# A change to a kernel

A Trainium2 kernel in raw Bass. Each change is traced through the code before it is run; then its result is given, and at the end why.

## The inputs

From the reference program:

~~~python
kernel_name = 'mk_gnn_preln_d4_gnn_r8_c3aec7'
~~~

The reference program's inputs, by name, type and shape:

~~~text
x: float32 [1250, 512]
src: int32 [20000]
dst: int32 [20000]
edge_type_2: int32 [20000]
node_vec1: float32 [1250, 1]
L0_gnn_f_w1: float32 [64, 16]
L0_gnn_f_b1: float32 [16]
L0_gnn_f_w2: float32 [16, 16]
L0_gnn_f_b2: float32 [16]
L0_gnn_s1_w: float32 [4, 16, 512]
L0_gnn_s1_b: float32 [4, 512]
L0_gnn_b1_w: float32 [4, 16, 512]
L0_gnn_b1_b: float32 [4, 512]
L0_gnn_wq: float32 [4, 512, 512]
L0_gnn_bq: float32 [4, 512]
L0_gnn_wk: float32 [4, 512, 512]
L0_gnn_bk: float32 [4, 512]
L0_gnn_wv: float32 [4, 512, 512]
L0_gnn_bv: float32 [4, 512]
L0_gnn_wo: float32 [4, 512, 512]
L0_gnn_bo: float32 [4, 512]
L0_gnn_s2_w: float32 [4, 16, 512]
L0_gnn_s2_b: float32 [4, 512]
L0_gnn_b2_w: float32 [4, 16, 512]
L0_gnn_b2_b: float32 [4, 512]
L0_gnn_m_w1: float32 [4, 512, 512]
L0_gnn_m_b1: float32 [4, 512]
L0_gnn_m_w2: float32 [4, 512, 512]
L0_gnn_m_b2: float32 [4, 512]
L1_gnn_wc: float32 [512, 512]
L1_gnn_wn: float32 [512, 512]
L1_gnn_bias: float32 [512]
L2_gnn_basis1: float32 [30, 512, 512]
L2_gnn_att1: float32 [2, 30]
L2_gnn_gate_w1: float32 [2, 512, 1]
L2_gnn_root1: float32 [512, 512]
L2_gnn_bias1: float32 [512]
L2_gnn_basis2: float32 [30, 512, 512]
L2_gnn_att2: float32 [2, 30]
L2_gnn_gate_w2: float32 [2, 512, 1]
L2_gnn_root2: float32 [512, 512]
L2_gnn_bias2: float32 [512]
L3_gnn_label: int32 [1]
L3_gnn_W1_l: float32 [512, 512]
L3_gnn_W1_r: float32 [512, 512]
L3_gnn_b1: float32 [512]
L3_gnn_W2_l: float32 [512, 512]
L3_gnn_W2_r: float32 [512, 512]
L3_gnn_b2: float32 [512]
~~~

## The kernel

This version passes the check below. Parts that the changes do not touch are left out, as marked.

~~~python
from contextlib import ExitStack
import numpy as np
import concourse.bass as bass
from concourse import mybir
F32, F32R, F16, BF16 = mybir.dt.float32, mybir.dt.float32r, mybir.dt.float16, mybir.dt.bfloat16
I32 = mybir.dt.int32
ALU, ACT, AX = mybir.AluOpType, mybir.ActivationFunctionType, mybir.AxisListType
N, D, E = 1250, 512, 20000
P = 125
T = N // P
KD = D // 128
HEADS, BLOCKS, BASES = 4, 4, 30
DH = D // HEADS
COND, FREQS = 16, 32
# ... lines 15 to 20 stand in the diff
QUARTER = 314
HALF = 2 * QUARTER
HALVES = (0, N - HALF)
COLS = ((0, 418), (418, 416), (834, 416))
WIDE = ((0, 512), (512, 512), (1024, 226))
EPS = 1e-5
BIG = 1.0e30
# ... lines 28 to 31 left out
        self.slot, self.full, self.reuse, self.emptied = slot, full, reuse, emptied
# ... lines 33 to 98 left out
        self.n, self.slot, self.kind, self.h, self.j, self.before = n, n % 2, kind, h, j, before
def plan_scores():
    out, last = [], [None, None]
    def add(kind, h, j):
        s = Score(len(out), kind, h, j, last[len(out) % 2])
        last[s.slot] = s
# ... lines 105 to 116 left out
def build(nc, a, out):
    stack = ExitStack()
    with stack:
        def sem(name):
            return stack.enter_context(nc.semaphore(name))
# ... lines 122 to 128 stand in the diff
        big = sb("big", [128, T * D], F32)
# ... lines 130 to 136 stand in the diff
        mv = sb("mv", [P, T, 2], F32)
        var = sb("var", [P, T], F32)
        rstd = sb("rstd", [P, T], F32)
        nmr = sb("nmr", [P, T], F32)
        mhalf = sb("mhalf", [P, T], F32)
# ... lines 142 to 147 stand in the diff
        def in_quarters(rows):
            return rows.rearrange("p (b n) -> p b n", n=QUARTER)
        def lin_ps(job, parts, n, c0=0):
            return ps[0:parts, 3072 + 512 * job.slot + c0:3072 + 512 * job.slot + c0 + n]
# ... lines 152 to 155 left out
        def scale_ps(t):
            return ps[0:P, (t % 2) * 1024:(t % 2) * 1024 + D]
        def turn_ps(t):
            return ps[:, (t % 2) * 1024 + 512:(t % 2) * 1024 + 1024].rearrange("p (k n) -> p k n", k=KD)
        lin_full = sem("lin_full")
# ... lines 161 to 167 stand in the diff
        slot_hot_ready = sem("slot_hot_ready")
        row_hot_ready = sem("row_hot_ready")
        edge_placed = sem("edge_placed")
        carry_ready = sem("carry_ready")
        onehot_ready = sem("onehot_ready")
# ... lines 173 to 185 stand in the diff
        silu_ready = sem("silu_ready")
        zexp_ready = sem("zexp_ready")
# ... lines 188 to 211 left out
        xbias_done = sem("xbias_done")
        out_done = sem("out_done")
# ... lines 214 to 220 stand in the diff
        fb1 = sk("fb1", [COND, 1], F32)
        fb2 = sk("fb2", [128, 1], F32)
        freq = sk("freq", [2 * FREQS, 1], F32)
        quarter = sk("quarter", [2 * FREQS, 1], F32)
# ... lines 225 to 229 left out
        zexp = hidT[0:COND, 1, :]
        silu = hidT[0:COND, 2, :]
# ... lines 232 to 246 stand in the diff
        etyp = sa("etyp", [P, EC], I32)
# ... lines 248 to 254 stand in the diff
        src1 = sa("src1", [P, EC], F32)
        dst1 = sa("dst1", [P, EC], F32)
        cnt = sa("cnt", [P, BUCKETS], F32)
# ... lines 258 to 262 left out
        base = sa("base", [P, BUCKETS], F32)
# ... lines 264 to 268 left out
        ic = sa("ic", [P, EC], I32)
        slot_row = sa("slot_row", [P, EC], F32)
        slot_col = sa("slot_col", [P, EC], F32)
        gi = sa("gi", [128, GROUPS + 1], F32)
# ... lines 273 to 281 stand in the diff
        sl = sb_in(att)
        qk_hi = sl("qk_hi", [128, 2, 2, N], F32R)
        qk_lo = sl("qk_lo", [128, 2, 2, N], F32R)
        prob = sl("prob", [P, 3, HALF], F32)
        pacc = sl("pacc", [P, N], F32)
        oT = sl("oT", [128, N], F32)
        xn = pacc[:, 0:2 * D].rearrange("p (s d) -> p s d", d=D)
# ... lines 289 to 302 stand in the diff
        so = sb_in(post)
        pieces = so("pieces", [P, 2, T, D], F32R)
        counts_r = so("counts_r", [P, 2, T, P], F32R)
        ct2 = so("ct2", [P, T, N], F16)
        agg = so("agg", [P, T, D], F32)
        ring = [so(f"basis{s}", [128, D], F32) for s in range(3)]
        py = so("py", [P, 2, D], F32)
        att_w = big[:, KD * N:KD * N + 4 * BASES].rearrange("p (a r b) -> p a r b", a=2, r=2)
# ... lines 311 to 314 left out
        post.close()
        mixed = [[big[:, r * KD * D:(r + 1) * KD * D].rearrange("p (k n) -> p k n", n=D) for r in range(2)],
                 [w[0], w[1]]]
        post_in = sem("post_in")
# ... lines 319 to 324 stand in the diff
        row_ready = sem("row_ready")
        first_piece = sem("first_piece")
# ... lines 327 to 338 left out
        def _(sp):
            for dst_, name in ((esrc, "src"), (edst, "dst"), (etyp, "edge_type_2")):
                sp.dma_start(dst_[:], a[name].rearrange("(p c) -> p c", c=EC)).then_inc(edges_in, 16)
            sp.dma_start(x[:], a["x"].rearrange("(t p) d -> p t d", p=P)).then_inc(pre_in, 16)
            for dst_, name in ((fw1, "L0_gnn_f_w1"), (fw2, "fw2_stack"), (fb1, "f_b1"), (fb2, "fb2_stack")):
# ... lines 344 to 360 stand in the diff
            sp.dma_start(stage, a["cw1"][0]).then_inc(stage_in, 16)
            with sp.Fori(0, BLOCKS) as i:
# ... lines 363 to 371 left out
                sp.wait_ge(lin_full, g["v"][-1].full)
                load(0, "wo", i)
                sp.wait_ge(lin_full, g["proj"][HEADS - 1][-1].full)
                load(1, "m_w1", i)
                load(2, "m_w2", i)
                sp.wait_ge(lin_full, g["out"][HEADS - 1][-1].full)
# ... lines 378 to 380 left out
                sp.wait_ge(lin_full, g["up"][-1].full)
                load(1, "wq", i + 1)
                sp.wait_ge(lin_full, g["down"][-1].full)
# ... lines 384 to 392 left out
            sp.dma_start(big[:, KD * N:KD * N + 4 * BASES], a["att"].partition_broadcast(128)).then_inc(att_in, 16)
# ... lines 394 to 404 left out
            sp.wait_ge(out_done, 16 * T)
        @block.gpsimd
# ... lines 407 to 414 stand in the diff
            nc.gpsimd.memset(tri[:], 1.0)
            nc.gpsimd.memset(ones_sq[:], 1.0)
            nc.gpsimd.memset(ident[:], 0.0)
            nc.gpsimd.memset(ident16[:], 0.0)
            nc.gpsimd.memset(mhalf[:], -0.5)
            nc.gpsimd.memset(ones_f[:], 1.0)
# ... lines 421 to 428 stand in the diff
            for half in range(2):
                rows = slice(half * FREQS, (half + 1) * FREQS)
                nc.gpsimd.drain()
                nc.gpsimd.iota(freq[rows, :], pattern=[[0, 1]], base=1, channel_multiplier=1,
                               allow_small_or_imprecise_dtypes=True)
                nc.gpsimd.memset(quarter[rows, :], 0.25 * half)
            nc.gpsimd.drain()
            nc.gpsimd.affine_select(out=tri[:], in_=tri[:], compare_op=ALU.is_gt, fill=0.0, base=0,
                                    pattern=[[1, P]], channel_multiplier=-1)
            nc.gpsimd.affine_select(out=ident[:], in_=ident[:], compare_op=ALU.not_equal, fill=1.0, base=0,
                                    pattern=[[-1, 128]], channel_multiplier=1)
# ... lines 440 to 458 stand in the diff
            def stack_matrices(ln, loads):
                pool.wait_ge(stage_in, loads)
                mine = cw[:, 2 * ln:2 * ln + 2, :]
                nc.gpsimd.tensor_tensor(mine, stage, zcol[:].unsqueeze(1).to_broadcast([128, 2, D]), ALU.add)
# ... lines 463 to 468 left out
            with pool.Fori(0, BLOCKS) as i:
                for half in range(2):
                    pool.wait_ge(var_ready, at(i, 2, 2 + half))
# ... lines 472 to 475 left out
                    pool.wait_ge(xn_ready, at(i, 2 * T, T * (half + 1)))
# ... lines 477 to 483 left out
                    for h in range(HEADS):
                        for j in range(2 * T):
                            n = h * 2 * T + j
                            c0 = HALF * (j // T)
                            nn = HALVES[j // T] + HALF - c0
# ... lines 489 to 492 left out
                            if j % T == 0:
                                nc.gpsimd.tensor_tensor(pacc[:, c0:c0 + nn], prob[:, n % 3, p0:p0 + nn],
                                                        zcol[0:P, :].to_broadcast([P, nn]), ALU.add).then_inc(psum_done, 1)
# ... lines 496 to 501 left out
            g = plan_post(walk)
# ... lines 503 to 509 stand in the diff
                nc.gpsimd.tensor_tensor(rstd[:], var[:], mhalf[:], ALU.pow).then_inc(rstd_ready, 1)
            def add_bias(rows, row, read):
                pool.wait_ge(row_ready, read)
                nc.gpsimd.tensor_tensor(x[:], x[:], rows[:, row:row + 1, :].to_broadcast([P, T, D]),
                                        ALU.add).then_inc(pbias_done, 1)
            def late_load(dst_, src_, job, signal):
                pool.wait_ge(lin_full, job.full)
                nc.gpsimd.dma_start(dst_, src_).then_inc(signal, 16)
            def matrix(name):
                return a[name].rearrange("(k p) n -> p k n", p=128)
            def count_rows(d):
# ... lines 521 to 532 stand in the diff
            pool.wait_ge(rows3_in, 32)
            add_bias(brow, 2, 4 * T)
            late_load(w[0][:], matrix("W2_r"), g["sage", 0][-1], pw_in)
        @block.vector
        def _(dve):
            V = nc.vector
            def statistics(count, summed=False):
# ... lines 540 to 549 left out
                V.scalar_tensor_tensor(out=nmr[:], in0=mv[:, :, 0], scalar=-1.0, in1=rstd[:],
                                       op0=ALU.mult, op1=ALU.mult).then_inc(norm_ready, 1)
# ... lines 552 to 558 stand in the diff
            V.drain()
            V.tensor_tensor(ge, key[:].unsqueeze(1).to_broadcast([P, BUCKETS + 1, EC]),
                            thr[:].unsqueeze(2).to_broadcast([P, BUCKETS + 1, EC]), ALU.is_ge)
# ... lines 562 to 573 left out
            dve.wait_ge(lin_full, jt.full)
            V.tensor_scalar(toti[:], lin_ps(jt, 128, BUCKETS), float(GROUP - 1), None,
                            ALU.add).then_inc(lin_empty[jt.slot], 1)
            V.tensor_copy(base[:], lin_ps(jb, P, BUCKETS)).then_inc(lin_empty[jb.slot], 1)
# ... lines 578 to 608 left out
            for c in range(EC):
# ... lines 610 to 613 left out
                V.tensor_scalar(slot_hot[:, c % 4, 1, :], col_iota[0:P, 0:SLOTS], slot_col[:, c:c + 1], dst1[:, c:c + 1],
                                ALU.is_equal, ALU.mult).then_inc(slot_hot_ready, 1)
            V.tensor_tensor(gcmp[:], egr[:].unsqueeze(1).to_broadcast([128, GROUPS + 1, BUCKETS]),
                            gi[:].unsqueeze(2).to_broadcast([128, GROUPS + 1, BUCKETS]), ALU.is_le)
# ... lines 618 to 629 stand in the diff
                dve.wait_ge(phase_ready, 16)
                V.tensor_scalar(turns, noise, freq[:], 1.0 / 16.0, ALU.mult, ALU.mult)
# ... lines 632 to 649 left out
            def cond_low(n):
                (c0, nn), job = COLS[n], cj[n]
                dve.wait_ge(cond_hi, n + 1)
                V.scalar_tensor_tensor(out=condS[64:128, c0:c0 + nn],
                                       in0=ps[64:128, 3072 + 512 * job.slot:3072 + 512 * job.slot + nn],
                                       scalar=fb2[64:128, :], in1=condS[64:128, c0:c0 + nn].bitcast(F32),
                                       op0=ALU.add, op1=ALU.subtract).then_inc(lin_empty[job.slot], 1)
            dve.wait_ge(edge_placed, EC)
# ... lines 658 to 689 stand in the diff
            V.tensor_copy(ident_r[:, 0:P], ident[0:P, 0:P])
# ... lines 691 to 693 left out
            with dve.Fori(0, BLOCKS) as i:
                walk.enter(i, LIN_PER_BLOCK)
                g = plan_block(walk)
                def scale_rows(ln):
                    for t in range(T):
# ... lines 699 to 703 left out
                        V.scalar_tensor_tensor(out=y[:, t % 2, :], in0=scale_ps(t), scalar=1.0, in1=xn[:, t % 2, :],
                                               op0=ALU.add, op1=ALU.mult).then_inc(scaled_ready, 1)
                statistics(at(i, 2, 2), True)
                scale_rows(0)
                def low_parts(h):
                    for n, job in enumerate(g["proj"][h]):
                        which, (c0, nn) = n // 3, COLS[n % 3]
                        dve.wait_ge(hi_ready, at(i, 6 * HEADS, 6 * h + n + 1))
                        V.scalar_tensor_tensor(out=qk_lo[:, h % 2, which, c0:c0 + nn], in0=lin_ps(job, 128, nn),
                                               scalar=bcol[:, which, h:h + 1],
                                               in1=qk_hi[:, h % 2, which, c0:c0 + nn].bitcast(F32),
                                               op0=ALU.add, op1=ALU.subtract).then_inc(lin_empty[job.slot], 1)
                def masked_max(h, j):
# ... lines 717 to 720 left out
                    V.tensor_tensor_reduce(out=score_ps(s.slot), in0=score_ps(s.slot), in1=in_quarters(mneg[:, t, c0:c0 + HALF]),
                                           scale=1.0, scalar=-BIG, op0=ALU.add, op1=ALU.max,
# ... lines 723 to 738 left out
                for h in range(HEADS):
                    for j in range(2 * T):
                        n = h * 2 * T + j
                        t, c0, nn = j % T, HALVES[j // T], HALF
# ... lines 743 to 778 left out
            def mix(n):
                for _ in range(2 * n):
# ... lines 781 to 784 left out
                    for r in range(2):
                        acc = mixed[layer][r][:, k, :]
                        scale = att_w[:, layer, r, b:b + 1]
# ... lines 788 to 868 left out
            for t in range(T):
                job = g["mean3", 0][t]
                dve.wait_ge(lin_full, job.full)
                V.scalar_tensor_tensor(out=agg[:, t, :], in0=lin_ps(job, P, D), scalar=per_node[:, t:t + 1],
                                       in1=brow[:, 0, :], op0=ALU.mult, op1=ALU.add).then_inc(lin_empty[job.slot], 1)
                V.drain()
                job = g["self3", 0][t]
                add_to(agg, t, job).then_inc(lin_empty[job.slot], 1)
# ... lines 877 to 887 left out
        def _(act):
            A = nc.scalar
# ... lines 890 to 892 left out
            cj = [walk.take() for _ in range(3)]
# ... lines 894 to 901 stand in the diff
                        A.activation(x[:, t, :], x[:, t, :], ACT.Relu, bias=nmr[:, t:t + 1], scale=rstd[:, t:t + 1]).then_inc(x0_ready, 1)
                    act.wait_ge(emb_ready, 1)
                    A.activation(emb, turns, ACT.Sin, scale=6.2831850)
                    A.drain().then_inc(emb_ready, 1)
                if g == PREP[1]:
                    for (c0, nn), job in zip(COLS, hj):
                        act.wait_ge(lin_full, job.full)
                        A.activation(z[:, c0:c0 + nn], lin_ps(job, COND, nn), ACT.Identity, bias=fb1[:]).then_inc(lin_empty[job.slot], 1)
                    A.drain()
                    A.activation(zexp, z, ACT.Exp, scale=-1.0).then_inc(zexp_ready, 1)
                if g in COND_AT:
                    (c0, nn), job = COLS[COND_AT.index(g)], cj[COND_AT.index(g)]
                    act.wait_ge(lin_full, job.full)
# ... lines 915 to 931 stand in the diff
                def norm(ln, count):
                    act.wait_ge(norm_ready, count)
                    for t in range(T + 1):
                        if t < T:
                            if t >= 2:
                                act.wait_ge(scaled_ready, at(i, 2 * T, ln * T + t - 1))
                            A.activation(xn[:, t % 2, :], x[:, t, :], ACT.Identity, bias=nmr[:, t:t + 1],
                                         scale=rstd[:, t:t + 1]).then_inc(xn_ready, 1)
                        if t:
                            act.wait_ge(turn_full, at(i, 2 * T, ln * T + t))
                            A.activation(yT[:, :, (t - 1) * P:t * P], turn_ps(t - 1)[:, :, 0:P], ACT.Copy).then_inc(turned_ready, 1)
                norm(0, at(i, 2, 2))
                act.wait_ge(blkc_in, at(i, 32, 32))
                def high_parts(h):
                    for n, job in enumerate(g["proj"][h]):
                        which, (c0, nn) = n // 3, COLS[n % 3]
                        act.wait_ge(lin_full, job.full)
                        A.activation(qk_hi[:, h % 2, which, c0:c0 + nn], lin_ps(job, 128, nn), ACT.Identity,
                                     bias=bcol[:, which, h:h + 1]).then_inc(hi_ready, 1)
                def max_row(h):
# ... lines 952 to 958 stand in the diff
                    act.wait_ge(pv_done, at(i, EXPS, h * 2 * T + (half + 1) * T))
                    if h == 0 and half == 0:
# ... lines 961 to 963 left out
                    A.activation(in_quarters(oT[:, HALVES[half]:HALVES[half] + HALF]), o_halves, ACT.Copy).then_inc(o_copied, 1)
# ... lines 965 to 967 left out
                for h in range(HEADS):
                    for j in range(2 * T):
# ... lines 970 to 974 left out
                        A.activation(in_quarters(prob[:, n % 3, :]), score_ps(s.slot), ACT.Exp, scale=DH ** -0.5).then_inc(exp_done, 1)
# ... lines 976 to 983 left out
                for n, job in enumerate(g["up"]):
                    k, (c0, nn) = n // 3, COLS[n % 3]
                    act.wait_ge(lin_full, job.full)
# ... lines 987 to 991 left out
            def turned(jobs, src_, func, to, ready=None, first=None, scaled=True):
                for t in range(T + 1):
                    if t < T:
# ... lines 995 to 998 left out
                        if scaled:
                            A.activation(py[:, t % 2, :], src_[:, t, :], func, bias=nmr[:, t:t + 1],
                                         scale=rstd[:, t:t + 1]).then_inc(row_ready, 1)
                        else:
                            A.activation(py[:, t % 2, :], src_[:, t, :], func).then_inc(row_ready, 1)
                    if t:
                        job = jobs[t - 1]
                        act.wait_ge(lin_full, job.full)
                        A.activation(to[:, :, (t - 1) * P:t * P],
                                     lin_ps(job, 128, KD * P).rearrange("p (k n) -> p k n", k=KD),
                                     ACT.Copy).then_inc(lin_empty[job.slot], 1)
            converted = []
            def convert_counts(counts, gathers, tiles):
                for t in tiles:
                    n = len(converted)
                    if n >= 2:
                        act.wait_ge(lin_full, converted[n - 2].full)
                    A.activation(counts_r[:, n % 2, :, :], counts[:, :, t * P:(t + 1) * P], ACT.Copy).then_inc(counts_ready, 1)
                    converted.append(gathers[t])
            def high_parts_and_counts(jobs, counts, gathers, scale=None):
                convert_counts(counts, gathers, range(2))
                for t, job in enumerate(jobs):
                    act.wait_ge(lin_full, job.full)
                    A.activation(pieces[:, 0, t, :], lin_ps(job, P, D), ACT.Copy,
                                 scale=1.0 if scale is None else scale(t)).then_inc(first_piece, 1)
                convert_counts(counts, gathers, range(2, T))
            def gate_logits(layer):
                job = g["gate", layer]
                act.wait_ge(lin_full, job.full)
                A.activation(gate[:].rearrange("p t r -> p (t r)"), lin_ps(job, P, 2 * T), ACT.Exp,
                             scale=-1.0).then_inc(lin_empty[job.slot], 1)
                A.drain().then_inc(gate_exp, 1)
                act.wait_ge(gate_ready, layer + 1)
            act.wait_ge(norm_ready, 10)
            turned(g["norm1"], x, ACT.Relu, yT)
            high_parts_and_counts(g["beta1"], ct, g["mean1"])
# ... lines 1035 to 1042 stand in the diff
            gate_logits(1)
            for r, counts in ((0, ct), (1, ct2)):
# ... lines 1045 to 1051 stand in the diff
        @block.tensor
        def _(pe):
            mm = nc.tensor.matmul
            walk = Walk()
            def reuse(job):
# ... lines 1057 to 1063 stand in the diff
            hj = [walk.take() for _ in range(3)]
            cj = [walk.take() for _ in range(3)]
            for c in range(EC):
                pe.wait_ge(row_hot_ready, c + 1)
                pe.wait_ge(slot_hot_ready, c + 1)
                mm(o_ps[:, 0:2 * SLOTS], row_hot[:, c % 4, :], slot_hot[:, c % 4, :, :].rearrange("p a s -> p (a s)"),
                   start=(c == 0), stop=(c == EC - 1)).then_inc(edge_placed, 1)
            for g in range(GROUPS):
                if g >= 2:
                    pe.wait_ge(run_ready, g - 1)
                for j in range(STEPS):
# ... lines 1075 to 1081 stand in the diff
                    pe.wait_ge(carry_ready, g)
                    pe.wait_ge(run_ready, g)
                    for c0, nn in WIDE:
                        last = mm(ps[0:P, (g % 2) * 1536 + c0:(g % 2) * 1536 + c0 + nn], carry[:, g % 2, :],
                                  run[:, (g - 1) % RUNS, c0:c0 + nn], start=False, stop=True)
                    last.then_inc(group_full, 1)
                if g == PREP[1]:
                    pe.wait_ge(pre_in, 80)
                    pe.wait_ge(emb_ready, 2)
                    for (c0, nn), job in zip(COLS, hj):
                        reuse(job)
                        mm(lin_ps(job, COND, nn), fw1[:], emb[:, c0:c0 + nn], start=True, stop=True).then_inc(lin_full, 1)
                if g in COND_AT:
# ... lines 1095 to 1097 left out
                    mm(lin_ps(job, 128, nn), fw2[:], silu[:, c0:c0 + nn], start=True, stop=True).then_inc(lin_full, 1)
            pe.wait_ge(run_ready, GROUPS)
            for s in range(T):
# ... lines 1101 to 1103 left out
                for t in range(T):
# ... lines 1105 to 1107 left out
                    last = nc.tensor.transpose(dst_ps[:, c0:c0 + P], ct[:, t, s * P:(s + 1) * P], ident16[:])
                last.then_inc(crow_ps_full, 1)
            pe.wait_ge(crow_copied, T)
            def row_product(job, lhs, t, weight):
                reuse(job)
                for k in range(KD):
                    last = mm(lin_ps(job, P, D), lhs[:, k, t * P:(t + 1) * P], weight[:, k, :],
                              start=(k == 0), stop=(k == KD - 1))
                last.then_inc(lin_full, 1)
            def col_product(job, lhs, chunk, weight, m):
                c0, nn = COLS[chunk]
                reuse(job)
                for k in range(KD):
                    last = mm(lin_ps(job, 128, nn), weight[:, k, m * 128:(m + 1) * 128], lhs[:, k, c0:c0 + nn],
                              start=(k == 0), stop=(k == KD - 1))
                last.then_inc(lin_full, 1)
            with pe.Fori(0, BLOCKS) as i:
# ... lines 1125 to 1127 left out
                def affine(ln):
                    for t in range(T + 1):
# ... lines 1130 to 1132 left out
                        if t:
# ... lines 1134 to 1137 left out
                            for k in range(KD):
# ... lines 1139 to 1141 left out
                                last = mm(o[:, 0:P], y[:, (t - 1) % 2, k * 128:(k + 1) * 128], ident[0:P, 0:P],
# ... lines 1143 to 1161 left out
                def max_scores(h, j):
# ... lines 1163 to 1165 left out
                    for b in range(2):
                        c0 = HALVES[j % 2] + b * QUARTER
                        last = mm(score_ps(s.slot)[:, b, :], qk_hi[:, h % 2, 0, t * P:(t + 1) * P],
# ... lines 1169 to 1185 left out
                def weighted_values(h, j):
# ... lines 1187 to 1190 left out
                    for b in range(2):
                        last = mm(o_halves[:, b, :], vrow[:, t, h * DH:(h + 1) * DH],
# ... lines 1193 to 1195 left out
                def max_row(h):
                    pe.wait_ge(neg_max_ready, at(i, HEADS, h + 1))
                    for n, job in enumerate(g["mrow"][h]):
                        reuse(job)
                        tiles = range(4 * n, min(4 * n + 4, T))
                        for t in tiles:
                            last = mm(lin_ps(job, 1, P + 1, (t - 4 * n) * (P + 1)), nmx[:, t:t + 1], ident_r[:],
# ... lines 1203 to 1219 left out
                for h in range(HEADS):
# ... lines 1221 to 1236 left out
                    for t in range(T):
                        last = mm(lin_ps(job, P, 1, t), pacc[:, t * P:(t + 1) * P], ones_f[0:P, 0:1], start=True, stop=True)
# ... lines 1239 to 1259 left out
            def turn(jobs):
                for t, job in enumerate(jobs):
# ... lines 1262 to 1264 left out
                    for k in range(KD):
                        last = nc.tensor.transpose(lin_ps(job, 128, P, k * P), py[:, t % 2, k * 128:(k + 1) * 128],
                                                   ident[0:P, 0:P])
                    last.then_inc(lin_full, 1)
# ... lines 1269 to 1271 left out
            def gather(job, t, first, self_=None):
# ... lines 1273 to 1280 left out
                for k in range(T):
                    if t == 0:
                        pe.wait_ge(pieces_ready, first + k + 1)
                    for piece in range(2):
                        last = mm(lin_ps(job, P, D), counts_r[:, slot, k, :], pieces[:, piece, k, :],
                                  start=(self_ is None and k == 0 and piece == 0), stop=(k == T - 1 and piece == 1))
                last.then_inc(lin_full, 1)
            def edge_counts(job, mats):
                reuse(job)
                for t in range(T):
# ... lines 1291 to 1297 stand in the diff
                row_product(job, yT, t, w[0])
            edge_counts(g["count"], ct)
            pe.wait_ge(w_in[1], 32 * BLOCKS + 16)
            for t in range(T):
                gather(g["mean1"][t], t, 0)
# ... lines 1303 to 1310 stand in the diff
                for t in range(T):
                    for k in range(KD):
                        last = mm(lin_ps(job, P, 2, 2 * t), lhs[:, k, t * P:(t + 1) * P], gate_w[:, layer, k, :],
                                  start=(k == 0), stop=(k == KD - 1))
                last.then_inc(lin_full, 1)
# ... lines 1316 to 1318 left out
                for r in range(2):
                    for t, job in enumerate(g["msg", layer, r]):
                        row_product(job, lhs, t, mixed[layer][r])
                    for t, job in enumerate(g["agg", layer, r]):
                        gather(job, t, T * (1 + 2 * layer + r), (lhs, w[2]) if r == 0 else None)
# ... lines 1324 to 1330 stand in the diff
                row_product(job, yT, t, w[0])
            for t in range(T):
# ... lines 1333 to 1387 left out
~~~

## The check

Each version is built for the chip and then run in the instruction-level simulator with its race detector on. The run must end, and the outputs must be finite and agree with the reference within bounds. A version can fail by a data race, a semaphore race, a deadlock, NaN or inf, wrong values, a read of memory that it has not written, or a refusal by the build. The simulator fills memory that was never written with NaN and refuses most reads of bytes that still belong to an earlier tile.

## Change 1, to the kernel above

~~~diff
--- before.py
+++ after.py
@@ -15,6 +15,7 @@
 EC = E // P
 BUCKETS = 2 * T
 RUNS = 4
+PLACE = T * N + 12
 GROUP, STEPS = 512, 4
 GROUPS = (E + BUCKETS * (GROUP - 1)) // GROUP
 SLOTS = GROUPS * STEPS
@@ -122,7 +123,7 @@
         def sb_in(ctx):
             return lambda name, shape, dt: ctx.enter_context(nc.sbuf_tensor(name, shape, dt))
         sb = sb_in(stack)
-        typed_t = nc.dram_tensor("typed_t", (2 * N, N), F16, kind="Internal").ap()
+        ct2_d = nc.dram_tensor("ct2_d", (N, N), F16, kind="Internal").ap()
         crow_d = nc.dram_tensor("crow_d", (N, N), F16, kind="Internal").ap()
         x = sb("x", [P, T, D], F32)
         yT = sb("yT", [128, KD, N], F32)
@@ -130,7 +131,6 @@
         vrow = big[0:P, :].rearrange("p (t d) -> p t d", d=D)
         hidT = big[:, 0:KD * N].rearrange("p (k n) -> p k n", n=N)
         w = [sb(f"w{s}", [128, KD, D], F32) for s in range(3)]
-        ct = sb("ct", [P, T, N], F16)
         ident = sb("ident", [128, 128], F32)
         brow = sb("brow", [P, 3, D], F32)
         stats = sb("stats", [P, T, 6], F32)
@@ -142,6 +142,10 @@
         ones_f = sb("ones_f", [128, 1], F32)
         zcol = sb("zcol", [128, 1], F32)
         tick = sb("tick", [1, MAXES], F32)
+        places = ExitStack()
+        typed = sb_in(places)("typed", [P, BUCKETS // T * PLACE // 2], I32)
+        places.close()
+        ct = sb("ct_place", [P, PLACE], F16)[:, 0:T * N].rearrange("p (t n) -> p t n", n=N)
         ps = stack.enter_context(nc.psum_tensor("ps", [128, 8 * 512], F32))
         def in_banks(p, c0):
             return ps[0:p, c0:c0 + 1024].rearrange("p (b n) -> p b n", n=512)[:, :, 0:QUARTER]
@@ -161,7 +165,6 @@
         lin_empty = [sem(f"lin_empty{s}") for s in range(2)]
         consts_set = sem("consts_set")
         edges_in = sem("edges_in")
-        rows_init = sem("rows_init")
         payload_ready = sem("payload_ready")
         ecount_ready = sem("ecount_ready")
         tri_done = sem("tri_done")
@@ -173,13 +176,13 @@
         onehot_used = sem("onehot_used")
         group_full = sem("group_full")
         run_ready = sem("run_ready")
-        rows_out = [sem(f"rows_out{s}") for s in range(RUNS)]
-        typed_in = [sem(f"typed_in{t}") for t in range(T // 2)]
+        bucket_placed = sem("bucket_placed")
+        ct2_out = [sem(f"ct2_out{t}") for t in range(T // 2)]
         ct_ready = sem("ct_ready")
         crow_ps_full = sem("crow_ps_full")
         crow_copied = sem("crow_copied")
         mneg_ready = sem("mneg_ready")
-        crow_out = [sem(f"crow_out{s}") for s in range(2)]
+        crow_out = [sem(f"crow_out{s}") for s in range(4)]
         pre_in = sem("pre_in")
         phase_ready = sem("phase_ready")
         emb_ready = sem("emb_ready")
@@ -214,7 +217,7 @@
         sums_read = sem("sums_read")
         keep = ExitStack()
         sk = sb_in(keep)
-        mneg = sk("mneg", [P, T, N], BF16)
+        mneg = sk("mneg", [P, PLACE], BF16)[:, 0:T * N].rearrange("p (t n) -> p t n", n=N)
         condS = sk("condS", [128, N + 2], F32R)
         fw1 = sk("fw1", [2 * FREQS, COND], F32)
         fw2 = sk("fw2", [COND, 128], F32)
@@ -232,15 +235,14 @@
         adj = ExitStack()
         sa = sb_in(adj)
         onehot_src = sa("onehot_src", [128, 4, N], F16)
-        onehot_dst = sa("onehot_dst", [128, 4, P], F16)
+        onehot_dst = sa("onehot_dst", [128, 2, STEPS, P], F16)
         col_iota = sa("col_iota", [128, N], F16)
         run = sa("run", [P, RUNS, N], F16)
         row_hot = sa("row_hot", [P, 4, 128], F16)
         slot_hot = sa("slot_hot", [P, 4, 2, SLOTS], F16)
         carry = sa("carry", [P, 2, P], F16)
-        typed1 = mneg[:].bitcast(F16)
-        crow = sa("crow", [P, 2, N], F16)
-        zero_row = sa("zero_row", [P, N], F16)
+        typed1 = mneg.bitcast(F16)
+        crow = sa("crow", [P, 4, N], F16)
         ident16 = sa("ident16", [P, P], F16)
         esrc = sa("esrc", [P, EC], I32)
         edst = sa("edst", [P, EC], I32)
@@ -248,7 +250,7 @@
         key = sa("key", [P, EC], F32)
         thr = sa("thr", [P, BUCKETS + 1], F32)
         ge = yT[0:P, :, :].rearrange("p k n -> p (k n)")[:, 0:(BUCKETS + 1) * EC].rearrange("p (b c) -> p b c", c=EC)
-        oh = mneg[:].rearrange("p t n -> p (t n)").bitcast(F32)[:, 0:BUCKETS * EC].rearrange("p (b c) -> p b c", c=EC)
+        oh = sa("oh", [P, BUCKETS, EC], F32)[:]
         incl = big[0:P, 0:BUCKETS * EC].rearrange("p (b c) -> p b c", c=EC)
         zero = sa("zero", [128, 1], F32)
         bsum = sa("bsum", [P, EC], F32)
@@ -273,9 +275,8 @@
         gcmp = sa("gcmp", [128, GROUPS + 1, BUCKETS], F32)
         bk = sa("bk", [128, GROUPS + 1], F32)
         same = sa("same", [128, GROUPS], F32)
-        rowf = sa("rowf", [128, GROUPS], F32)
-        rowi = sa("rowi", [128, GROUPS], I32)
-        part = sa("part", [128, 1], F32)
+        placef = sa("placef", [128, GROUPS], F32)
+        placei = sa("placei", [128, GROUPS], I32)
         es = sa("es", [128, 2, SLOTS], F32)
         adj.close()
         att = ExitStack()
@@ -289,14 +290,14 @@
         y = prob[:].rearrange("p s n -> p (s n)")[:, 0:2 * D].rearrange("p (s d) -> p s d", d=D)
         cw = sl("cw", [128, 4, D], F32R)
         stage = oT[:, 0:2 * D].rearrange("p (a d) -> p a d", d=D)
-        mrow = sl("mrow", [1, N], F32R)
+        mrow = sl("mrow", [128, N], F32R)
         bcol = sl("bcol", [128, 3, KD], F32)
         mxp = sl("mxp", [P, T, 2], F32)
         nmx = sl("nmx", [P, T], F32R)
         mx = sl("mx", [P, T], F32)
         ident_r = sl("ident_r", [P, P + 1], F32R)
         rden = sl("rden", [P, T], F32)
-        ones_r = sl("ones_r", [1, 128], F32R)
+        ones_r = sl("ones_r", [128, 128], F32R)
         att.close()
         keep.close()
         post = ExitStack()
@@ -319,6 +320,7 @@
         pw_in = sem("pw_in")
         ct2_in = sem("ct2_in")
         ctr_in = sem("ctr_in")
+        ct0_ready = sem("ct0_ready")
         basis_in = [sem(f"basis_in{s}") for s in range(3)]
         basis_used = sem("basis_used")
         xout_ready = sem("xout_ready")
@@ -344,17 +346,12 @@
                 sp.dma_start(dst_[:], a[name]).then_inc(pre_in, 16)
             for s, name in ((0, "wv"), (1, "wq"), (2, "wk")):
                 sp.dma_start(w[s][:], a[name][0].rearrange("(k p) n -> p k n", p=128)).then_inc(w_in[s], 16)
-            sp.wait_ge(consts_set, 1)
-            for b in range(BUCKETS):
-                sp.dma_start(typed_t[b * P:(b + 1) * P, :], zero_row[:]).then_inc(rows_init, 16)
             sp.wait_ge(payload_ready, 1)
             sp.dma_start(noise, a["node_vec1"].partition_broadcast(2 * FREQS)).then_inc(phase_ready, 16)
-            for s in range(RUNS):
-                sp.wait_ge(rows_out[s], 16 * ((GROUPS + RUNS - 1 - s) // RUNS))
+            sp.wait_ge(bucket_placed, GROUPS)
             for t in range(0, T, 2):
-                for r, to in ((0, ct), (1, typed1)):
-                    sp.dma_start(to[:, t:t + 2, :], typed_t[r * N + t * P:r * N + (t + 2) * P, :]
-                                 .rearrange("(t p) n -> p t n", p=P)).then_inc(typed_in[t // 2], 16)
+                sp.dma_start(ct2_d[t * P:(t + 2) * P, :].rearrange("(t p) n -> p t n", p=P),
+                             typed1[:, t:t + 2, :]).then_inc(ct2_out[t // 2], 16)
             walk = Walk()
             walk.n = 8
             sp.wait_ge(blk_done, 1)
@@ -407,8 +404,6 @@
         def _(pool):
             def drained_inc(s):
                 nc.gpsimd.drain().then_inc(s, 1)
-            nc.gpsimd.memset(zero_row[:], 0.0)
-            drained_inc(consts_set)
             nc.gpsimd.iota(thr[:], pattern=[[P, BUCKETS + 1]], base=0, channel_multiplier=0,
                            allow_small_or_imprecise_dtypes=True)
             nc.gpsimd.memset(zero[:], 0.0)
@@ -421,8 +416,6 @@
             nc.gpsimd.memset(zcol[:], 0.0)
             nc.gpsimd.memset(tick[:], 0.0)
             nc.gpsimd.iota(gi[:], pattern=[[1, GROUPS + 1]], base=0, channel_multiplier=0,
-                           allow_small_or_imprecise_dtypes=True)
-            nc.gpsimd.iota(part[:], pattern=[[0, 1]], base=0, channel_multiplier=1,
                            allow_small_or_imprecise_dtypes=True)
             nc.gpsimd.iota(col_iota[:], pattern=[[1, N]], base=1, channel_multiplier=0,
                            allow_small_or_imprecise_dtypes=True)
@@ -440,19 +433,21 @@
             nc.gpsimd.affine_select(out=ident16[:], in_=ident16[:], compare_op=ALU.not_equal, fill=1.0, base=0,
                                     pattern=[[-1, P]], channel_multiplier=1)
             drained_inc(consts_set)
+            nc.gpsimd.memset(typed[:], 0)
             pool.wait_ge(payload_ready, 1)
             for c in range(EC):
                 if c >= 4:
                     pool.wait_ge(edge_placed, c - 3)
                 nc.gpsimd.tensor_scalar(row_hot[:, c % 4, :], col_iota[0:P, 0:128], slot_row[:, c:c + 1], None,
                                         ALU.is_equal).then_inc(row_hot_ready, 1)
-            pool.wait_ge(rows_init, 16 * BUCKETS)
+            nc.gpsimd.drain()
             for g in range(GROUPS):
                 pool.wait_ge(run_ready, g + 1)
-                nc.gpsimd.indirect_dma_start(
-                    out=typed_t, out_offset=bass.IndirectOffsetOnAxis(ap=rowi[0:P, g:g + 1], axis=0),
-                    in_=run[:, g % RUNS, :], in_offset=None,
-                    bounds_check=2 * N - 1, oob_is_err=False).then_inc(rows_out[g % RUNS], 16)
+                place = pool.value_load(placei[0:1, g:g + 1], min_val=0, max_val=(PLACE + (T - 1) * N) // 2)
+                if g:
+                    pool.wait_ge(bucket_placed, g)
+                nc.gpsimd.tensor_copy(typed[:, bass.ds(place, N // 2)],
+                                      run[:, g % RUNS, :].bitcast(I32)).then_inc(bucket_placed, 1)
                 if g == PREP[0] - 2:
                     pool.wait_ge(var_ready, 1)
                     nc.gpsimd.tensor_tensor(rstd[:], var[:], mhalf[:], ALU.pow).then_inc(rstd_ready, 1)
@@ -503,7 +498,7 @@
             pool.wait_ge(blk_done, BLOCKS + 1)
             nc.gpsimd.memset(ones_h[:], 1.0)
             nc.gpsimd.drain().then_inc(consts_set, 1)
-            nc.gpsimd.dma_start(ct2[:], typed_t[N:2 * N, :].rearrange("(t p) n -> p t n", p=P)).then_inc(ct2_in, 16)
+            nc.gpsimd.dma_start(ct2[:], ct2_d.rearrange("(t p) n -> p t n", p=P)).then_inc(ct2_in, 16)
             pool.wait_ge(post_in, 48)
             def norm_power(count):
                 pool.wait_ge(var_ready, count)
@@ -521,12 +516,16 @@
                 return d.rearrange("(t p) n -> p t n", p=P)
             norm_power(10)
             add_bias(brow, 0, T)
-            late_load(ct[:], count_rows(typed_t[0:N, :]), g["mean1"][-1], ctr_in)
+            pool.wait_ge(lin_full, g["mean1"][-1].full)
+            pool.wait_ge(ct2_in, 16)
+            for t in range(T):
+                nc.gpsimd.tensor_tensor(ct[:, t, :], ct[:, t, :], ct2[:, t, :], ALU.subtract)
+            nc.gpsimd.drain().then_inc(ct0_ready, 1)
             norm_power(11)
             add_bias(brow, 2, 2 * T)
             late_load(w[2][:], matrix("root2"), g["agg", 0, 0][-1], pw_in)
             late_load(w[0][:], matrix("W1_l"), g["msg", 1, 0][-1], pw_in)
-            late_load(ct[:], count_rows(crow_d), g["agg", 1, 0][-1], ctr_in)
+            late_load(ct, count_rows(crow_d), g["agg", 1, 0][-1], ctr_in)
             late_load(w[2][:], matrix("W2_l"), g["agg", 1, 0][-1], pw_in)
             late_load(w[1][:], matrix("W1_r"), g["msg", 1, 1][-1], pw_in)
             norm_power(12)
@@ -552,7 +551,7 @@
             walk = Walk()
             jb, jt = walk.take(), walk.take()
             dve.wait_ge(edges_in, 48)
-            dve.wait_ge(consts_set, 2)
+            dve.wait_ge(consts_set, 1)
             V.tensor_scalar(key[:], etyp[:], 0.0, float(N), ALU.not_equal, ALU.mult)
             V.drain()
             V.tensor_tensor(key[:], key[:], edst[:], ALU.add)
@@ -618,12 +617,15 @@
             V.drain()
             V.tensor_reduce(bk[:], gcmp[:], AX.X, ALU.add)
             V.drain()
+            V.tensor_scalar(bk[:], bk[:], float(BUCKETS - 1), None, ALU.min)
+            V.drain()
             V.tensor_tensor(same[:], bk[:, 0:GROUPS], bk[:, 1:GROUPS + 1], ALU.is_equal)
-            V.tensor_scalar(rowf[:], bk[:, 0:GROUPS], float(P), part[:], ALU.mult, ALU.add)
-            V.drain()
-            V.scalar_tensor_tensor(out=rowf[:], in0=same[:], scalar=1.0e6, in1=rowf[:], op0=ALU.mult, op1=ALU.add)
-            V.drain()
-            V.tensor_copy(rowi[:], rowf[:])
+            V.tensor_scalar(placef[:], bk[:, 0:GROUPS], float(T), float((PLACE - T * N) // 2), ALU.is_ge, ALU.mult)
+            V.drain()
+            V.scalar_tensor_tensor(out=placef[:], in0=bk[:, 0:GROUPS], scalar=float(N // 2), in1=placef[:],
+                                   op0=ALU.mult, op1=ALU.add)
+            V.drain()
+            V.tensor_copy(placei[:], placef[:])
             def first_norm():
                 dve.wait_ge(pre_in, 80)
                 statistics(1)
@@ -658,32 +660,34 @@
             V.tensor_copy(es[:].rearrange("p a s -> p (a s)"), o_ps[:, 0:2 * SLOTS])
             V.drain()
             for g in range(GROUPS):
+                if g >= 2:
+                    dve.wait_ge(onehot_used, STEPS * (g - 1))
+                V.tensor_tensor(onehot_dst[:, g % 2, :, :], col_iota[:, 0:P].unsqueeze(1).to_broadcast([128, STEPS, P]),
+                                es[:, 1, g * STEPS:(g + 1) * STEPS].unsqueeze(2).to_broadcast([128, STEPS, P]), ALU.is_equal)
                 for j in range(STEPS):
                     n = g * STEPS + j
                     if n >= 4:
                         dve.wait_ge(onehot_used, n - 3)
-                    V.tensor_scalar(onehot_dst[:, n % 4, :], col_iota[:, 0:P], es[:, 1, n:n + 1], None, ALU.is_equal)
                     V.tensor_scalar(onehot_src[:, n % 4, :], col_iota[:], es[:, 0, n:n + 1], None, ALU.is_equal).then_inc(onehot_ready, 1)
-                if g:
-                    if g >= 3:
-                        dve.wait_ge(group_full, g - 1)
-                    V.tensor_scalar(carry[:, g % 2, :], ident16[:], same[0:P, g - 1:g], None, ALU.mult).then_inc(carry_ready, 1)
                 if g == PREP[0]:
                     first_norm()
                 if g == PREP[2]:
                     finish_silu()
                 if g - 2 in COND_AT:
                     cond_low(COND_AT.index(g - 2))
+            dve.wait_ge(bucket_placed, GROUPS)
             for t in range(T):
-                dve.wait_ge(typed_in[t // 2], 32)
                 V.tensor_tensor(ct[:, t, :], ct[:, t, :], typed1[:, t, :], ALU.add).then_inc(ct_ready, 1)
             for s in range(T):
                 dve.wait_ge(crow_copied, s + 1)
-                V.tensor_scalar(mneg[:, s, :], crow[:, s % 2, :], 0.0, -BIG, ALU.is_equal, ALU.mult).then_inc(mneg_ready, 1)
+                if s % 2 == 0:
+                    dve.wait_ge(ct2_out[s // 2], 16)
+                V.tensor_scalar(mneg[:, s, :], crow[:, s % 4, :], 0.0, -BIG, ALU.is_equal, ALU.mult).then_inc(mneg_ready, 1)
             dve.wait_ge(x0_ready, T)
-            for s in range(2):
-                dve.wait_ge(crow_out[s], 16 * (T // 2))
+            for s in range(4):
+                dve.wait_ge(crow_out[s], 16 * ((T + 3 - s) // 4))
             V.memset(ones_r[:].bitcast(F32), 1.0)
+            V.memset(mrow[:].bitcast(F32), 0.0)
             V.memset(condS[:, N:N + 2].bitcast(F32), 0.0)
             V.memset(ident_r[:].bitcast(F32), 0.0)
             V.drain()
@@ -894,8 +898,10 @@
             for g in range(GROUPS):
                 act.wait_ge(*((group_full, g) if g else (onehot_used, STEPS)))
                 if g >= RUNS:
-                    act.wait_ge(rows_out[g % RUNS], 16 * (g // RUNS))
+                    act.wait_ge(bucket_placed, g - RUNS + 1)
                 A.activation(run[:, g % RUNS, :], ps[0:P, (g % 2) * 1536:(g % 2) * 1536 + N], ACT.Copy).then_inc(run_ready, 1)
+                if g + 1 < GROUPS:
+                    A.activation(carry[:, (g + 1) % 2, :], ident16[:], ACT.Copy, scale=same[0:P, g:g + 1]).then_inc(carry_ready, 1)
                 if g == PREP[0]:
                     act.wait_ge(norm_ready, 1)
                     for t in range(T):
@@ -915,17 +921,17 @@
                     A.activation(condS[:, c0:c0 + nn], lin_ps(job, 128, nn), ACT.Identity, bias=fb2[:]).then_inc(cond_hi, 1)
             for s in range(T):
                 act.wait_ge(crow_ps_full, s + 1)
-                if s >= 2:
-                    act.wait_ge(crow_out[s % 2], 16 * (s // 2))
-                    act.wait_ge(mneg_ready, s - 1)
+                if s >= 4:
+                    act.wait_ge(crow_out[s % 4], 16 * (s // 4))
+                    act.wait_ge(mneg_ready, s - 3)
                 src_ps = ps[0:P, (s % 2) * 1024:(s % 2) * 1024 + 1024].bitcast(F16)
                 for t0, nt in ((0, 8), (8, T - 8)):
-                    A.activation(crow[:, s % 2, t0 * P:(t0 + nt) * P].rearrange("p (t n) -> p t n", n=P),
+                    A.activation(crow[:, s % 4, t0 * P:(t0 + nt) * P].rearrange("p (t n) -> p t n", n=P),
                                  src_ps[:, t0 * 128:t0 * 128 + nt * (P + 1)].rearrange("p (t n) -> p t n", n=P + 1)[:, :, 0:P],
                                  ACT.Copy)
                 A.drain().then_inc(crow_copied, 1)
                 act.wait_ge(crow_copied, s + 1)
-                act.dma_start(crow_d[s * P:(s + 1) * P, :], crow[:, s % 2, :]).then_inc(crow_out[s % 2], 16)
+                act.dma_start(crow_d[s * P:(s + 1) * P, :], crow[:, s % 4, :]).then_inc(crow_out[s % 4], 16)
             with act.Fori(0, BLOCKS) as i:
                 walk.enter(i, LIN_PER_BLOCK)
                 g = plan_block(walk)
@@ -952,7 +958,7 @@
                     for n, job in enumerate(g["mrow"][h]):
                         t0, t1 = 4 * n, min(4 * n + 4, T)
                         act.wait_ge(lin_full, job.full)
-                        A.activation(mrow[:, t0 * P:t1 * P].rearrange("o (t n) -> o t n", n=P),
+                        A.activation(mrow[0:1, t0 * P:t1 * P].rearrange("o (t n) -> o t n", n=P),
                                      lin_ps(job, 1, (t1 - t0) * (P + 1)).rearrange("o (t n) -> o t n", n=P + 1)[:, :, 0:P],
                                      ACT.Copy).then_inc(lin_empty[job.slot], 1)
                 def copy_o(h, half):
@@ -1035,8 +1041,7 @@
             act.wait_ge(norm_ready, 11)
             turned(g["norm2"], x, ACT.Relu, yT)
             gate_logits(0)
-            act.wait_ge(ctr_in, 16)
-            act.wait_ge(ct2_in, 16)
+            act.wait_ge(ct0_ready, 1)
             for r, counts in ((0, ct), (1, ct2)):
                 high_parts_and_counts(g["msg", 0, r], counts, g["agg", 0, r], lambda t: gate[:, t, r:r + 1])
             turned(g["turn2"], agg, ACT.Relu, hidT, ready=agg_ready, first=0, scaled=False)
@@ -1045,7 +1050,7 @@
                 high_parts_and_counts(g["msg", 1, r], counts, g["agg", 1, r], lambda t: gate[:, t, r:r + 1])
             act.wait_ge(norm_ready, 12)
             turned(g["norm3"], x, ACT.Relu, yT)
-            act.wait_ge(ctr_in, 32)
+            act.wait_ge(ctr_in, 16)
             high_parts_and_counts(g["sage", 0], ct, g["mean3", 0])
             turned(g["turn3"], agg, ACT.Tanh, hidT, ready=agg_ready, first=T, scaled=False)
             high_parts_and_counts(g["sage", 1], ct, g["mean3", 1])
@@ -1057,7 +1062,7 @@
                 if job.reuse is not None:
                     pe.wait_ge(lin_empty[job.slot], job.reuse)
             jb, jt = walk.take(), walk.take()
-            pe.wait_ge(consts_set, 2)
+            pe.wait_ge(consts_set, 1)
             pe.wait_ge(ecount_ready, 1)
             mm(lin_ps(jb, P, BUCKETS), tri[:], cnt[:], start=True, stop=True).then_inc(lin_full, 1)
             mm(lin_ps(jt, 128, BUCKETS), ones_sq[:], cnt[:], start=True, stop=True).then_inc(lin_full, 1)
@@ -1075,7 +1080,7 @@
                     n = g * STEPS + j
                     pe.wait_ge(onehot_ready, n + 1)
                     for c0, nn in WIDE:
-                        last = mm(ps[0:P, (g % 2) * 1536 + c0:(g % 2) * 1536 + c0 + nn], onehot_dst[:, n % 4, :],
+                        last = mm(ps[0:P, (g % 2) * 1536 + c0:(g % 2) * 1536 + c0 + nn], onehot_dst[:, g % 2, j, :],
                                   onehot_src[:, n % 4, c0:c0 + nn], start=(j == 0), stop=(g == 0 and j == STEPS - 1))
                     last.then_inc(onehot_used, 1)
                 if g:
@@ -1291,7 +1296,7 @@
                     for k in range(T):
                         last = mm(lin_ps(job, P, 1, t), mats[:, k, t * P:(t + 1) * P], ones_h[:], start=(k == 0), stop=(k == T - 1))
                 last.then_inc(lin_full, 1)
-            pe.wait_ge(consts_set, 3)
+            pe.wait_ge(consts_set, 2)
             turn(g["norm1"])
             pe.wait_ge(w_in[0], 32 * BLOCKS + 16)
             for t, job in enumerate(g["beta1"]):
@@ -1303,8 +1308,6 @@
                 row_product(g["self1"][t], yT, t, w[1])
             turn(g["norm2"])
             pe.wait_ge(w_in[2], 32 * BLOCKS + 16)
-            pe.wait_ge(ctr_in, 16)
-            pe.wait_ge(ct2_in, 16)
             for layer, lhs in ((0, yT), (1, hidT)):
                 job = g["gate", layer]
                 reuse(job)
@@ -1324,7 +1327,7 @@
                 if layer == 0:
                     turn(g["turn2"])
             turn(g["norm3"])
-            pe.wait_ge(ctr_in, 32)
+            pe.wait_ge(ctr_in, 16)
             edge_counts(g["degree"], ct)
             pe.wait_ge(pw_in, 64)
             for t, job in enumerate(g["sage", 0]):
~~~

### Trace

1. The hunks in order:
- Constant `PLACE = T*N + 12` = 12512.
- `typed_t` and `zero_row` go; `ct2_d` (N x N, F16) arrives.
- `typed` (I32, 12512 words) is opened and closed ahead of `ct_place`. `ct` and `mneg` become padded slices.
- Semaphores: out go `rows_init`, `rows_out`, `typed_in`; in come `bucket_placed`, `ct2_out[5]`, `crow_out[4]`, `ct0_ready`.
- `onehot_dst` becomes [128,2,4,P], `crow` has 4 slots, `oh` gets its own bytes, `rowf`/`rowi`/`part` become `placef`/`placei`.
- `mrow` and `ones_r` take 128 partitions.
- SP: zero-row stores and typed loads go; `ct2_d` stores come.
- Pool: `memset(typed)`, `value_load` plus a dynamic `tensor_copy`; later `ct - ct2`.
- DVE: `bk` clamp, place arithmetic, one wide `onehot_dst` op, carry removed.
- ACT: carry added, `crow` on 4 slots, waits renumbered.
- PE: waits renumbered, `onehot_dst[:, g % 2, j, :]`.

2. Does `typed` lie exactly over `ct_place` and `mneg`? `typed` is 2*12512//2 = 12512 words = 50048 bytes. `ct_place` is 25024 bytes, which is 782*32, so `mneg`, the first `keep` tensor, starts at byte 25024 if nothing is opened between. The printed lines between open only `ps` (PSUM) and semaphores. With T*N = 12500, the pad is 12 halves = 6 words. Bucket 10 must start at word 6256: 10*625 + 6 = 6256. Bucket 19: 11875 + 6 = 11881, equal to `(12512+11250)//2` = 11881, ending at 12506, inside 12512. Closed by this arithmetic.

3. Are the place values right for all 59 groups? GROUPS = 30220//512 = 59. `bk` counts bucket ends at or before g, and reaches 20 past the last real group. Formerly the row went out of bounds and was dropped. Now `ALU.min` with 19 sends such a group to bucket 19. `same` is computed after the clamp, so these groups count as the same bucket; their slots hold no edges, and `carry` brings the whole previous run. The rewrite stores the same totals. A non-final group of a bucket writes a partial sum that the next overwrites in order, since `pool.wait_ge(bucket_placed, g)` stands before each copy. Empty buckets keep the memset zero. Closed.

4. `value_load(placei[0:1, g:g+1])`: who orders it? DVE writes `placei`, later drains, then raises `onehot_ready`; PE raises `onehot_used`, ACT raises `run_ready`, and the pool waits `run_ready, g+1` first. The chain is complete. Whether 59 loads fit the registers cannot be told from the code; this stays a residual build risk.

5. The copy moves F16 pairs as I32. `run` slots are 2500 bytes apart, so words are aligned. Could an fp32 path round them? Small integer counts such as 1.0 = 0x3C00 have zero low bits: a word 0x3C003C00 spans bits 29 to 10, 20 bits, within 24. For the counts that 20000 edges over 1250x1250 pairs give, even a float path keeps them. Closed either way.

6. `memset(typed[:], 0)` waits for nothing. Old users of those bytes: `oh` was a view of `mneg` and now has its own tensor `oh`. `ct` had only the SP load, now removed. The first copy follows `nc.gpsimd.drain()` after the `row_hot` loop, so memset and copy are ordered. No other printed early user exists.

7. Run ring: ACT at g = 4 waits `bucket_placed, 1`, the copy of group 0; g = 58 waits 55, the copy of group 54. Slot 58%4 = 2 = 54%4. Correct. PE's read of `run[(g-1)%4]` is covered by `group_full, g`.

8. Carry: ACT at g writes slot (g+1)%2, last read by PE in group g-1. At g = 2 ACT has waited `group_full, 2`, so group 1's product is done. PE waits `carry_ready, g`; the g-th increment is the carry for group g. At g = 0 ACT writes carry 1 after `onehot_used, 4`, which lies behind DVE's `same` and the pool's `ident16` through PE. ACT reads `same[0:P, g:g+1]`, old DVE index g-1 for group g. The last trip g = 58 writes none. No cycle: PE group 1 needs carry 1 and run 0, both free of group 1.

9. `onehot_dst`: at g = 2 DVE waits `onehot_used, 4`, the end of group 0, then overwrites slot 0. At g = 58 it waits 228 = 4*57, the end of group 56. Both broadcasts have shape [128,4,125]. `onehot_ready` comes from the following op on the same queue, and the Trainium skill's VectorE page says an unheld DVE op may start early; still the increment belongs to a full 1250-column op issued after the 500-element one, and the queue is strict FIFO. The former arrangement was the shorter op followed by the same increment. For j = 1 to 3 no new dst write exists.

10. PREP waits: DVE's `first_norm` at PREP[0] needs `rstd_ready`, sent by the pool after its copy at PREP[0]-2, which needs runs up to that group. DVE has issued all those one-hots and ACT supplies those carries before its own `norm_ready` wait. No deadlock.

11. Ending the build of `ct`: DVE and SP wait `bucket_placed, GROUPS`. SP reads `typed1` while DVE also only reads it. DVE writes `mneg[:, s]` after `ct2_out[s//2]` = 16 at even s, each semaphore serving one two-tile DMA. All five are waited on, so `ct2_d` has landed before `blk_done` releases the pool's load.

12. `crow`: s = 4 waits `crow_out[0]` 16 and `mneg_ready` 1; s = 9 waits `crow_out[1]` 32 and `mneg_ready` 6. DVE's final counts (13,12,11,10)//4 = 3,3,2,2 match stores {0,4,8},{1,5,9},{2,6},{3,7}. Closed.

13. `mrow` memset of zeros over old `adj` bytes: by then DVE has waited for crow copies, crow stores and bucket placement, so the PE, ACT and DMA readers and the pool's `placei` loads are finished. ACT fills row 0 through `mrow[0:1, ...]`; rows 1 to 127 are zero, `ones_r` is one, so a 128-deep product adds only zeros. The using PE lines are left out, but both operands grew together.

14. `ct0`: pool waits the last mean1 gather, so ACT's conversions and PE's `count` reads of `ct` are over, then `ct2_in, 16`. Subtraction of these small integer counts in F16 is exact. ACT waits `ct0_ready`, which covers `ct2` too. PE's removed waits matter only if lines 1316-1318 read `ct` directly; printed gathers read `counts_r`. `ctr_in` has one load left and both waits say 16. `consts_set` now counts 1 and 2, matching DVE 1, PE 1 and 2.

15. Space: `adj` printed tensors come to about 68 KB including `oh` 12800 and `crow` 10000, while `att` takes about 72 KB from the same base. `adj` has about ten small omitted lines, and `post` reaches higher than both. The F16 pads add 24 bytes each, within 32-byte rounding. No clear overflow.

16. Nothing traced fails. The riskiest new access is the dynamic `typed[:, bass.ds(place, N // 2)]`, closed by `bucket_placed` and the bound 11881 + 625 = 12506. Register use of `value_load` and unseen lines remain. The forecast is a pass.

Verdict before the run: it passes the check (chance of passing: 77 in 100).

### Result

The version read memory that it had not written, or went out of bounds.

~~~text
RuntimeError: Attempt to read data for sbuf tensor ct_place (id: 24) accessed memory that's potentially conflicting with
  - typed (line 124, 
~~~

## Trying a fix

The message, cut after "line 124,", says that a read through `ct_place` met bytes still belonging to `typed`. `typed` covers 50048 bytes; `ct_place` and `mneg` take 25024 each. The pool's memset and 59 dynamic copies write all counts under the name `typed`. After `bucket_placed`, DVE's add reads `ct[:, t, :]`, never written as `ct_place`. The change's separate `ct_place` allocation set this off: equal addresses do not transfer ownership. `typed1`, a bitcast of `mneg`, has the same slip in DVE's add and SP's `ct2_d` store. These readers must address the tensor that wrote the bytes. Making both `ct` and `mneg` views of `typed` cures every such read, while the two old allocations remain as reservations. Renaming only the add's inputs would leave the SP store failing.

~~~diff
--- before.py
+++ after.py
@@ -146,5 +146,6 @@
         typed = sb_in(places)("typed", [P, BUCKETS // T * PLACE // 2], I32)
         places.close()
-        ct = sb("ct_place", [P, PLACE], F16)[:, 0:T * N].rearrange("p (t n) -> p t n", n=N)
+        sb("ct_place", [P, PLACE], F16)
+        ct = typed[:, 0:PLACE // 2].bitcast(F16)[:, 0:T * N].rearrange("p (t n) -> p t n", n=N)
         ps = stack.enter_context(nc.psum_tensor("ps", [128, 8 * 512], F32))
         def in_banks(p, c0):
@@ -218,5 +219,6 @@
         keep = ExitStack()
         sk = sb_in(keep)
-        mneg = sk("mneg", [P, PLACE], BF16)[:, 0:T * N].rearrange("p (t n) -> p t n", n=N)
+        sk("mneg", [P, PLACE], BF16)
+        mneg = typed[:, PLACE // 2:PLACE].bitcast(BF16)[:, 0:T * N].rearrange("p (t n) -> p t n", n=N)
         condS = sk("condS", [128, N + 2], F32R)
         fw1 = sk("fw1", [2 * FREQS, COND], F32)
~~~

Counts, their sum and the mask are now written and read through `typed`, so no read crosses names. Allocation sizes, addresses and semaphore counts stay unchanged. Later `post` tensors overwrite only the `mneg` half; `ct` stays reserved by `ct_place`. The risk is a check that judges whole tensors instead of bytes, or a later fault that this early stop hid, in the carry, the row padding or the reused counts. A pass is more likely than not. Chance of passing: 77 in 100.

The patched version passed the check.

The pass bears out the ownership cause and shows no second fault in this check; the patched version was not run on a chip. Addresses, copies and semaphores stay the same, so the patch only quiets the check and gives up no part of the change. That the old `mneg` began exactly at byte 25024 of `typed` rests also on lines 152 to 155 and 188 to 211, which are left out and must open no SBUF tensor. Another place is DVE's add: it could read both halves through `typed` and write `ct`, with `typed1` also cut from `typed` for SP's store; that variant was not run.

## Why change 1 failed

The check decides this by ownership: bytes belong to the tensor through which they were last written, and most reads through another tensor at the same address are refused, these among them. Before the change, SP's DMAs wrote `ct` and `typed1` under the tensors that the later reads named. Semaphore `bucket_placed` already ordered the copies before the reads, and a chip knows addresses, not tensor names, so by the code only the checker objects (chip not run).

The trace in hindsight. Step 2 asked the wrong question. It tested only whether `typed` "lie[s] exactly over `ct_place` and `mneg`" and closed "by this arithmetic", as if equal addresses made the handover legal. The stated check refuses most reads of bytes that still belong to an earlier tile, and `places.close()` followed by `sb("ct_place", ...)` sets that situation up in print.

Step 6 looked for old users of the bytes but did not ask under which name the new writes are made. Step 11 followed the reads of `typed1` and settled only their order. Listing the writers of `ct` before its first add would have shown the gap: the SP load was gone, and both new writes say `typed`.

Step 16 named the dynamic copy as the riskiest access and closed it by a semaphore and a bound, neither of which concerns ownership. Its "Nothing traced fails" was false, since the reads of `ct` and `typed1` that steps 2 and 11 had passed were the ones that the check refuses. The counts in steps 2, 3, 7 and 12 hold, and the patched version keeps them.

To carry over. When a change fills a buffer through one tensor and reads it through another allocated over the same bytes, list the writers by tensor name before the first read; for most reads matching addresses and a correct semaphore do not satisfy this simulator, while views cut from one tensor do.
